# A change to a kernel

A Trainium2 kernel in raw Bass. Each change is traced through the code before it is run; then its result is given, and at the end why.

## The inputs

From the reference program:

~~~python
kernel_name = 'mk_dlrm_tower_d1_rec_r8_99ea77'
~~~

The reference program's inputs, by name, type and shape:

~~~text
r_dense_features: float32 [512, 128]
ids: int32 [512, 26]
tbl_0: float32 [1250, 128]
tbl_1: float32 [12500, 128]
tbl_2: float32 [1000, 128]
tbl_3: float32 [1000, 128]
tbl_4: float32 [1000, 128]
tbl_5: float32 [1250, 128]
tbl_6: float32 [12500, 128]
tbl_7: float32 [125000, 128]
tbl_8: float32 [12500, 128]
tbl_9: float32 [1000, 128]
tbl_10: float32 [1000, 128]
tbl_11: float32 [1250, 128]
tbl_12: float32 [12500, 128]
tbl_13: float32 [12500, 128]
tbl_14: float32 [1250, 128]
tbl_15: float32 [1250, 128]
tbl_16: float32 [1250, 128]
tbl_17: float32 [1000, 128]
tbl_18: float32 [1000, 128]
tbl_19: float32 [1250, 128]
tbl_20: float32 [1000, 128]
tbl_21: float32 [12500, 128]
tbl_22: float32 [1000, 128]
tbl_23: float32 [1250, 128]
tbl_24: float32 [1250, 128]
tbl_25: float32 [1250, 128]
W_top1: float32 [607, 512]
b_top1: float32 [512]
W_top2: float32 [512, 256]
b_top2: float32 [256]
W_top3: float32 [256, 1]
~~~

## The kernel

This version passes the check below.

~~~python
import concourse.bass as bass
from concourse import mybir
from contextlib import ExitStack
P = 128
B, D = 512, 128
TABLES = 26
F = TABLES + 1
TILES = B // P
S, Q = 4, 32
BLOCK = 32
PER_DMA = P // BLOCK
BLOCKS = B // BLOCK
R = P // BLOCK
E = Q // R
ONEHOT = [2, 3, 4, 9, 10, 17]
NOH = len(ONEHOT)
OH_ROWS, OH_CHUNKS = 1000, 8
OH_K = OH_ROWS // OH_CHUNKS
GATHERED = [t for t in range(TABLES) if t not in ONEHOT]
NGA = len(GATHERED)
SLOTS = [t + 1 for t in ONEHOT] + [0] + [t + 1 for t in GATHERED]
DENSE_SLOT = NOH
DMAS = NGA // PER_DMA
GATHER_SLOT = DENSE_SLOT + 1
PARTS = [(0, 2), (2, DMAS)]
ROW_BUFS = R
FP = 32
G1 = F - 1
PAIRS = F * (F - 1) // 2
PAIR_CHUNKS = 3
PC = PAIRS // PAIR_CHUNKS
H1, H2 = 512, 256
M1, M2 = H1 // P, H2 // P
QB = 4
GB = Q // QB
RAW_BUFS, PART_BUFS, OH_BUFS = 3, 2, 8
ACT_CHUNK = OH_CHUNKS - 1
HALF = OH_CHUNKS // 2
PACK = 5
STARTS = range(1, F - 1, PACK)
def rectangle(a):
    return [(f, g) for g in range(a, min(a + PACK, F)) for f in range(a)]
def diagonal(n):
    return [(a + i, a + i + n) for a in STARTS for i in range(PACK - n)]
PACKED = {}
ORDER = []
for part, members in ([(("rectangle", a), rectangle(a)) for a in (*STARTS, F - 1)]
                      + [(("diagonal", n), diagonal(n)) for n in range(1, PACK)]):
    PACKED[part] = len(ORDER)
    ORDER += members
assert len(ORDER) == len(set(ORDER)) == PAIRS
LATE = 14
def tower(nc, ids_gather, table_start, ids_oh, dense, tables, gather_tables, w1_dense, w1_pairs, b1, w2, b2, w3, y):
    f32, f32r, i32 = mybir.dt.float32, mybir.dt.float32r, mybir.dt.int32
    ALU, ACT = mybir.AluOpType, mybir.ActivationFunctionType
    with ExitStack() as ctx:
        def sb(name, shape, dt=f32):
            return ctx.enter_context(nc.sbuf_tensor(name, shape, dt))
        def sem(name):
            return ctx.enter_context(nc.semaphore(name))
        ids_sb = sb("ids_sb", [P, BLOCKS, DMAS], i32)
        start_sb = sb("start_sb", [P, DMAS], i32)
        index = sb("index", [P, BLOCKS * DMAS], i32)
        ids_rep = sb("ids_rep", [P, NOH, B], i32)
        dense_sb = sb("dense_sb", [P, TILES, D])
        rows = sb("rows", [P, ROW_BUFS, DMAS, D])
        feat = sb("feat", [P, TILES, Q, S, FP])
        ident = sb("ident", [P, P])
        row_no_i = sb("row_no_i", [P, OH_CHUNKS], i32)
        row_no = sb("row_no", [P, OH_CHUNKS])
        minus_row_no = sb("minus_row_no", [P, 1])
        distance = sb("distance", [P, B])
        raw = sb("raw", [P, RAW_BUFS, OH_CHUNKS, D])
        hi = sb("hi", [P, PART_BUFS, OH_CHUNKS, D], f32r)
        lo = sb("lo", [P, PART_BUFS, OH_CHUNKS, D], f32r)
        onehot = sb("onehot", [P, OH_BUFS, B], f32r)
        gram = sb("gram", [P, 2, Q, S, G1])
        turned = sb("turned", [P, G1, Q])
        packed = sb("packed", [P, PAIRS])
        pairsT = sb("pairsT", [PC, PAIR_CHUNKS, P])
        wd = sb("wd", [P, 2, H1])
        wds = sb("wds", [P, H1])
        wp = sb("wp", [PC, PAIR_CHUNKS, H1])
        w2_sb = sb("w2_sb", [P, M1, H2])
        w3_sb = sb("w3_sb", [P, M2])
        b1_sb = sb("b1_sb", [P, M1])
        b2_sb = sb("b2_sb", [P, M2])
        h1 = sb("h1", [P, M1, P])
        h2 = sb("h2", [P, M2, P])
        y_sb = sb("y_sb", [1, B])
        ps = [ctx.enter_context(nc.psum_tensor(f"ps{i}", [P, 512], f32)) for i in range(8)]
        ps_feat = ps[0:2]
        ps_gram = ps[2:6]
        ps_lookup = ps[4:6]
        ps_zt = ps[6]
        ps_mlp = ps[7]
        ids_landed, ids_oh_landed = sem("ids_landed"), [sem(f"ids_oh_landed{i}") for i in range(NOH)]
        dense_landed, w1_landed, w23_landed = sem("dense_landed"), sem("w1_landed"), sem("w23_landed")
        raw_landed = [sem(f"raw_landed{i}") for i in range(RAW_BUFS)]
        rows_landed = [[sem(f"rows_landed{h}_{j}") for j in range(len(PARTS))] for h in range(ROW_BUFS)]
        index_ready, dense_done, dense_out = sem("index_ready"), sem("dense_done"), sem("dense_out")
        distance_ready, onehot_ready_a = sem("distance_ready"), sem("onehot_ready_a")
        ident_ready, row_no_made, row_no_ready, pad_ready = (sem("ident_ready"), sem("row_no_made"),
                                                             sem("row_no_ready"), sem("pad_ready"))
        hi_ready, lo_ready, onehot_ready, onehot_used, lookup_out = (
            sem("hi_ready"), sem("lo_ready"), sem("onehot_ready"), sem("onehot_used"), sem("lookup_out"))
        feat_done, feat_out = sem("feat_done"), sem("feat_out")
        gram_done, gram_out_v, gram_out_a = sem("gram_done"), sem("gram_out_v"), sem("gram_out_a")
        turned_ready, packed_v, packed_a = sem("turned_ready"), sem("packed_v"), sem("packed_a")
        zt_done, zt_out, wds_ready = sem("zt_done"), sem("zt_out"), sem("wds_ready")
        h1a_done, h1b_done, h1a_out, h1b_out = sem("h1a_done"), sem("h1b_done"), sem("h1a_out"), sem("h1b_out")
        h2a_done, h2b_done, h2a_out, h2b_out = sem("h2a_done"), sem("h2b_done"), sem("h2a_out"), sem("h2b_out")
        y_done, y_out, y_stored = sem("y_done"), sem("y_out"), sem("y_stored")
        block = ctx.enter_context(nc.Block())
        @block.gpsimd
        def _(pool):
            pool.iota(row_no_i[:, :], pattern=[[1, OH_CHUNKS]], base=0,
                      channel_multiplier=OH_CHUNKS).then_inc(row_no_made, 1)
            pool.memset(ident[:, :], 0.0).then_inc(ident_ready, 1)
            pool.wait_ge(ident_ready, 1)
            pool.affine_select(out=ident[:, :], in_=ident[:, :], compare_op=ALU.not_equal, fill=1.0, base=0,
                               pattern=[[-1, P]], channel_multiplier=1).then_inc(ident_ready, 1)
            pool.wait_ge(index_ready, 1)
            def gather_tile(t):
                for slot in range(R):
                    if t:
                        pool.wait_ge(feat_done, (t - 1) * R * len(PARTS) + (slot + 1) * len(PARTS))
                    for j, (a, b) in enumerate(PARTS):
                        for m in range(a, b):
                            pool.indirect_dma_start(
                                out=rows[:, slot, m, :], out_offset=None, in_=gather_tables,
                                in_offset=bass.IndirectOffsetOnAxis(
                                    ap=index[:, (t * R + slot) * DMAS + m:(t * R + slot) * DMAS + m + 1], axis=0),
                            ).then_inc(rows_landed[slot][j], 16)
            for t in range(TILES):
                gather_tile(t)
        @block.sync
        def _(sp):
            def load_ids(i):
                sp.dma_start(ids_rep[:, i, :], ids_oh[i, :].partition_broadcast(P)).then_inc(ids_oh_landed[i], 16)
            def load_table(i):
                src = tables[ONEHOT[i]].rearrange("(p c) d -> p c d", c=OH_CHUNKS)
                for a, b in ((0, 112), (112, OH_K)):
                    sp.dma_start(raw[a:b, i % RAW_BUFS], src[a:b]).then_inc(raw_landed[i % RAW_BUFS], 16)
            load_table(0)
            load_ids(0)
            load_ids(1)
            load_table(1)
            sp.dma_start(dense_sb[:, :, :], dense.rearrange("(t p) d -> p t d", p=P)).then_inc(dense_landed, 16)
            load_ids(2)
            load_table(2)
            for i in range(RAW_BUFS, NOH):
                load_ids(i)
            for i in range(RAW_BUFS, NOH):
                sp.wait_ge(lo_ready, 2 * (i - RAW_BUFS + 1))
                load_table(i)
            sp.dma_start(wd[:, :, :], w1_dense.rearrange("(k p) n -> p k n", p=P)).then_inc(w1_landed, 16)
            sp.dma_start(wp[:, :, :], w1_pairs.rearrange("(k p) n -> p k n", p=PC)).then_inc(w1_landed, 16)
            sp.dma_start(b1_sb[:, :], b1).then_inc(w1_landed, 16)
            sp.dma_start(w2_sb[:, :, :], w2.rearrange("(k p) n -> p k n", p=P)).then_inc(w23_landed, 16)
            sp.dma_start(w3_sb[:, :], w3).then_inc(w23_landed, 16)
            sp.dma_start(b2_sb[:, :], b2).then_inc(w23_landed, 16)
            sp.wait_ge(y_out, TILES)
            sp.dma_start(y.rearrange("b o -> o b"), y_sb[:, :]).then_inc(y_stored, 16)
            sp.wait_ge(y_stored, 16)
        @block.scalar
        def _(act):
            act.dma_start(ids_sb[:, :, :], ids_gather).then_inc(ids_landed, 16)
            act.dma_start(start_sb[:, :], table_start).then_inc(ids_landed, 16)
            def high_part(i):
                act.wait_ge(raw_landed[i % RAW_BUFS], 32 * (i // RAW_BUFS + 1))
                if i >= PART_BUFS:
                    act.wait_ge(onehot_used, OH_CHUNKS * (i - PART_BUFS + 1))
                for c in (0, HALF):
                    nc.scalar.activation(hi[0:OH_K, i % PART_BUFS, c:c + HALF], raw[0:OH_K, i % RAW_BUFS, c:c + HALF],
                                         ACT.Copy).then_inc(hi_ready, 1)
            def lookup_evacuate(i):
                act.wait_ge(onehot_used, OH_CHUNKS * (i + 1))
                nc.scalar.activation(
                    feat[:, :, :, :, i].rearrange("d t (r e) s -> d (t r) s e", e=E),
                    ps_lookup[i % 2][:, :].rearrange("d (k s e) -> d k s e", s=S, e=E), ACT.Copy).then_inc(lookup_out, 1)
            def dense_evacuate():
                act.wait_ge(dense_done, 1)
                nc.scalar.activation(
                    feat[:, :, :, :, DENSE_SLOT].rearrange("d t (r e) s -> d (t r) s e", e=E),
                    ps_zt[:, :].rearrange("d (k s e) -> d k s e", s=S, e=E), ACT.Copy).then_inc(dense_out, 1)
            def one_hot(i):
                n = i * OH_CHUNKS + ACT_CHUNK
                if i == 0:
                    act.wait_ge(row_no_ready, 2)
                act.wait_ge(ids_oh_landed[i], 16)
                if n >= OH_BUFS:
                    act.wait_ge(onehot_used, n - OH_BUFS + 1)
                nc.scalar.activation(distance[0:OH_K, :], ids_rep[0:OH_K, i], ACT.Abs,
                                     bias=minus_row_no[0:OH_K, :]).then_inc(distance_ready, 1)
                act.wait_ge(distance_ready, i + 1)
                nc.scalar.activation(onehot[0:OH_K, n % OH_BUFS], distance[0:OH_K, :], ACT.Relu, bias=1.0,
                                     scale=-1.0).then_inc(onehot_ready_a, 1)
            def feat_evacuate(k):
                t, r = divmod(k, R)
                for j, (a, b) in enumerate(PARTS):
                    act.wait_ge(feat_done, k * len(PARTS) + j + 1)
                    first = GATHER_SLOT + a * PER_DMA
                    nc.scalar.activation(
                        feat[:, t, r * E:(r + 1) * E, :, first:first + (b - a) * PER_DMA].rearrange("d e s f -> d f s e"),
                        ps_feat[j][:, 0:(b - a) * P].rearrange("d (f s e) -> d f s e", s=S, e=E),
                        ACT.Copy).then_inc(feat_out, 1)
            def gram_evacuate(t, k):
                act.wait_ge(gram_done, t * GB + k + 1)
                if t >= 2:
                    act.wait_ge(turned_ready, 2 * (t - 1))
                nc.scalar.activation(gram[:, t % 2, k * QB:(k + 1) * QB].rearrange("p q s g -> p (q s g)"),
                                     ps_gram[k % 4][:, 0:QB * S * G1], ACT.Copy).then_inc(gram_out_a, 1)
            def pack(t, starts, last):
                for a in starts:
                    n = min(PACK, F - a)
                    at = PACKED["rectangle", a]
                    step = nc.scalar.activation(packed[:, at:at + n * a].rearrange("p (g f) -> p g f", f=a),
                                                turned[:, a - 1:a - 1 + n, 0:a], ACT.Copy)
                if last:
                    step.then_inc(packed_a, 1)
            def pack_tile(t):
                act.wait_ge(turned_ready, 2 * t + 1)
                if t:
                    act.wait_ge(zt_done, t)
                pack(t, [a for a in (*STARTS, F - 1) if a >= LATE], False)
                act.wait_ge(turned_ready, 2 * t + 2)
                pack(t, [a for a in STARTS if a < LATE], True)
            def h1_first_half(t):
                act.wait_ge(h1a_done, t + 1)
                if t == 0:
                    act.wait_ge(w1_landed, 48)
                for m in range(M1 // 2):
                    last = nc.scalar.activation(h1[:, m, :], ps_mlp[:, m * P:(m + 1) * P], ACT.Relu,
                                                bias=b1_sb[:, m:m + 1])
                last.then_inc(h1a_out, 1)
            def h2_first_half(t):
                act.wait_ge(h2a_done, t + 1)
                if t == 0:
                    act.wait_ge(w23_landed, 48)
                nc.scalar.activation(h2[:, 0, :], ps_mlp[:, 0:P], ACT.Relu, bias=b2_sb[:, 0:1]).then_inc(h2a_out, 1)
            high_part(0)
            high_part(1)
            for i in range(NOH):
                one_hot(i)
                lookup_evacuate(i)
                if i + 2 < NOH:
                    high_part(i + 2)
                if i == 0:
                    dense_evacuate()
                else:
                    feat_evacuate(i - 1)
            for t in range(TILES):
                if t:
                    feat_evacuate(t * R + 1)
                gram_evacuate(t, 0)
                gram_evacuate(t, 1)
                if t:
                    pack_tile(t - 1)
                    feat_evacuate(t * R + 2)
                gram_evacuate(t, 2)
                gram_evacuate(t, 3)
                if t:
                    h1_first_half(t - 1)
                    feat_evacuate(t * R + 3)
                    h2_first_half(t - 1)
                    if t + 1 < TILES:
                        feat_evacuate((t + 1) * R)
            pack_tile(TILES - 1)
            h1_first_half(TILES - 1)
            h2_first_half(TILES - 1)
        @block.vector
        def _(dve):
            def low_part(i, half):
                dve.wait_ge(hi_ready, 2 * i + half + 1)
                if i >= PART_BUFS:
                    dve.wait_ge(onehot_used, OH_CHUNKS * (i - PART_BUFS + 1))
                c = half * HALF
                nc.vector.tensor_tensor(lo[0:OH_K, i % PART_BUFS, c:c + HALF], raw[0:OH_K, i % RAW_BUFS, c:c + HALF],
                                        hi[0:OH_K, i % PART_BUFS, c:c + HALF].bitcast(f32),
                                        ALU.subtract).then_inc(lo_ready, 1)
            def one_hots(i, half):
                if half == 0:
                    dve.wait_ge(ids_oh_landed[i], 16)
                for c in range(half * HALF, (half + 1) * HALF):
                    if c == ACT_CHUNK:
                        continue
                    n = i * OH_CHUNKS + c
                    if n >= OH_BUFS:
                        dve.wait_ge(onehot_used, n - OH_BUFS + 1)
                    nc.vector.tensor_scalar(onehot[0:OH_K, n % OH_BUFS], ids_rep[0:OH_K, i],
                                            row_no[0:OH_K, c:c + 1], None, ALU.is_equal).then_inc(onehot_ready, 1)
            def gram_evacuate(t, k):
                dve.wait_ge(gram_done, t * GB + k + 1)
                nc.vector.tensor_copy(gram[:, t % 2, k * QB:(k + 1) * QB].rearrange("p q s g -> p (q s g)"),
                                      ps_gram[k % 4][:, 0:QB * S * G1]).then_inc(gram_out_v, 1)
            def turn(t):
                dve.wait_ge(gram_out_v, (t + 1) * GB // 2)
                dve.wait_ge(gram_out_a, (t + 1) * GB // 2)
                if t:
                    dve.wait_ge(packed_a, t)
                    dve.wait_ge(packed_v, t)
                for a, b in ((LATE, F), (1, LATE)):
                    for s in range(S):
                        last = nc.vector.transpose(
                            turned[s * Q:(s + 1) * Q, a - 1:b - 1, :],
                            gram[s * Q:(s + 1) * Q, t % 2, :, s, a - 1:b - 1].rearrange("p q g -> p g q"))
                    last.then_inc(turned_ready, 1)
            def pack_diagonals(t):
                dve.wait_ge(turned_ready, 2 * t + 2)
                if t:
                    dve.wait_ge(zt_done, t)
                for n in range(1, PACK):
                    at, k = PACKED["diagonal", n], PACK - n
                    last = nc.vector.tensor_copy(
                        packed[:, at:at + k * len(STARTS)].rearrange("p (k i) -> p k i", i=k),
                        bass.AP(tensor=turned, offset=(n * Q + 1), ap=[[G1 * Q, P], [PACK * Q + PACK, len(STARTS)], [Q + 1, k]]))
                last.then_inc(packed_v, 1)
            def zt_evacuate(t):
                dve.wait_ge(zt_done, t + 1)
                nc.vector.tensor_copy(pairsT[:, :, :], ps_zt[0:PC, 0:PAIR_CHUNKS * P]
                                      .rearrange("p (c b) -> p c b", b=P)).then_inc(zt_out, 1)
            def h1_second_half(t):
                dve.wait_ge(h1b_done, t + 1)
                for m in range(M1 // 2, M1):
                    k = m - M1 // 2
                    last = nc.vector.tensor_scalar(h1[:, m, :], ps_zt[:, k * P:(k + 1) * P], b1_sb[:, m:m + 1], 0.0,
                                                   ALU.add, ALU.max)
                last.then_inc(h1b_out, 1)
            def h2_second_half(t):
                dve.wait_ge(h2b_done, t + 1)
                if t == 0:
                    dve.wait_ge(w23_landed, 48)
                nc.vector.tensor_scalar(h2[:, 1, :], ps_zt[:, 0:P], b2_sb[:, 1:2], 0.0,
                                        ALU.add, ALU.max).then_inc(h2b_out, 1)
            def y_evacuate(t):
                dve.wait_ge(y_done, t + 1)
                nc.vector.tensor_copy(y_sb[0:1, t * P:(t + 1) * P].rearrange("o (r s e) -> o s r e", r=R, s=S),
                                      ps_mlp[0:1, 0:P].rearrange("o (s r e) -> o s r e", s=S, r=R)).then_inc(y_out, 1)
            dve.wait_ge(row_no_made, 1)
            nc.vector.tensor_copy(row_no[:, :], row_no_i[:, :]).then_inc(row_no_ready, 1)
            dve.wait_ge(row_no_ready, 1)
            nc.vector.tensor_scalar(minus_row_no[:, :], row_no[:, ACT_CHUNK:ACT_CHUNK + 1], -1.0, None,
                                    ALU.mult).then_inc(row_no_ready, 1)
            dve.wait_ge(ids_landed, 32)
            nc.vector.tensor_tensor(index[:, :].rearrange("p (k m) -> p k m", m=DMAS), ids_sb[:, :, :],
                                    start_sb[:, :].unsqueeze(1).to_broadcast([P, BLOCKS, DMAS]),
                                    ALU.add).then_inc(index_ready, 1)
            for i in range(NOH):
                if i == 1:
                    nc.vector.memset(feat[:, :, :, :, F:FP].rearrange("d t q s f -> d (t q s) f"),
                                     0.0).then_inc(pad_ready, 1)
                for half in range(2):
                    one_hots(i, half)
                    low_part(i, half)
            dve.wait_ge(w1_landed, 48)
            nc.vector.tensor_tensor(wds[:, :], wd[:, 0, :], wd[:, 1, :], ALU.add).then_inc(wds_ready, 1)
            for t in range(TILES):
                if t:
                    turn(t - 1)
                    if t >= 2:
                        y_evacuate(t - 2)
                    pack_diagonals(t - 1)
                    zt_evacuate(t - 1)
                gram_evacuate(t, 4)
                gram_evacuate(t, 5)
                if t:
                    h1_second_half(t - 1)
                    h2_second_half(t - 1)
                gram_evacuate(t, 6)
                gram_evacuate(t, 7)
            turn(TILES - 1)
            y_evacuate(TILES - 2)
            pack_diagonals(TILES - 1)
            zt_evacuate(TILES - 1)
            h1_second_half(TILES - 1)
            h2_second_half(TILES - 1)
            y_evacuate(TILES - 1)
        @block.tensor
        def _(pe):
            def lookup(i):
                if i >= 2:
                    pe.wait_ge(lookup_out, i - 1)
                for c in range(OH_CHUNKS):
                    if c % HALF == 0:
                        pe.wait_ge(hi_ready, 2 * i + c // HALF + 1)
                        pe.wait_ge(lo_ready, 2 * i + c // HALF + 1)
                    n = i * OH_CHUNKS + c
                    if c == ACT_CHUNK:
                        pe.wait_ge(onehot_ready_a, i + 1)
                    else:
                        pe.wait_ge(onehot_ready, i * (OH_CHUNKS - 1) + c + 1)
                    nc.tensor.matmul(ps_lookup[i % 2][:, :], hi[0:OH_K, i % PART_BUFS, c], onehot[0:OH_K, n % OH_BUFS],
                                     start=(c == 0), stop=False)
                    last = nc.tensor.matmul(ps_lookup[i % 2][:, :], lo[0:OH_K, i % PART_BUFS, c],
                                            onehot[0:OH_K, n % OH_BUFS], start=False, stop=(c == OH_CHUNKS - 1))
                    last.then_inc(onehot_used, 1)
            def dense_transpose():
                pe.wait_ge(dense_landed, 16)
                for t in range(TILES):
                    last = nc.tensor.transpose(ps_zt[:, t * P:(t + 1) * P], dense_sb[:, t, :], ident[:, :])
                last.then_inc(dense_done, 1)
            def feat_transpose(k):
                slot, use = k % ROW_BUFS, k // ROW_BUFS
                for j, (a, b) in enumerate(PARTS):
                    if k:
                        pe.wait_ge(feat_out, (k - 1) * len(PARTS) + j + 1)
                    pe.wait_ge(rows_landed[slot][j], 16 * (b - a) * (use + 1))
                    for m in range(a, b):
                        last = nc.tensor.transpose(ps_feat[j][:, (m - a) * P:(m - a + 1) * P], rows[:, slot, m, :],
                                                   ident[:, :])
                    last.then_inc(feat_done, 1)
            def gram_bank(t, k):
                half = GB // 2
                if k >= half:
                    pe.wait_ge(gram_out_a, t * half + k - half + 1)
                elif t:
                    pe.wait_ge(gram_out_v, (t - 1) * half + k + 1)
                for i in range(QB):
                    q = k * QB + i
                    last = nc.tensor.matmul(ps_gram[k % 4][:, i * S * G1:(i + 1) * S * G1],
                                            feat[:, t, q].rearrange("d s f -> d (s f)"), feat[:, t, q, :, 1:F],
                                            start=True, stop=True)
                last.then_inc(gram_done, 1)
            def zt_transpose(t):
                pe.wait_ge(packed_v, t + 1)
                pe.wait_ge(packed_a, t + 1)
                if t:
                    pe.wait_ge(h2b_out, t)
                for c in range(PAIR_CHUNKS):
                    last = nc.tensor.transpose(ps_zt[0:PC, c * P:(c + 1) * P], packed[:, c * PC:(c + 1) * PC],
                                               ident[:, :])
                last.then_inc(zt_done, 1)
            def layer1(t):
                if t == 0:
                    pe.wait_ge(wds_ready, 1)
                    pe.wait_ge(w1_landed, 48)
                pe.wait_ge(zt_out, t + 1)
                if t:
                    pe.wait_ge(y_out, t)
                dense_t = feat[:, t, :, :, DENSE_SLOT].rearrange("d q s -> d s q")
                for m in range(M1):
                    half, k = divmod(m, M1 // 2)
                    out = (ps_mlp, ps_zt)[half][:, k * P:(k + 1) * P]
                    nc.tensor.matmul(out, wds[:, m * P:(m + 1) * P], dense_t, start=True, stop=False)
                    for c in range(PAIR_CHUNKS):
                        last = nc.tensor.matmul(out, wp[:, c, m * P:(m + 1) * P], pairsT[:, c, :],
                                                start=False, stop=(c == PAIR_CHUNKS - 1))
                    if k == M1 // 2 - 1:
                        last.then_inc((h1a_done, h1b_done)[half], 1)
            def layer2(t):
                if t == 0:
                    pe.wait_ge(w23_landed, 48)
                pe.wait_ge(h1a_out, t + 1)
                for m in range(M2):
                    for c in range(M1):
                        if m == 0 and c == M1 // 2:
                            pe.wait_ge(h1b_out, t + 1)
                        last = nc.tensor.matmul((ps_mlp, ps_zt)[m][:, 0:P], w2_sb[:, c, m * P:(m + 1) * P], h1[:, c, :],
                                                start=(c == 0), stop=(c == M1 - 1))
                    last.then_inc((h2a_done, h2b_done)[m], 1)
            def layer3(t):
                pe.wait_ge(h2a_out, t + 1)
                pe.wait_ge(h2b_out, t + 1)
                for c in range(M2):
                    last = nc.tensor.matmul(ps_mlp[0:1, 0:P], w3_sb[:, c:c + 1], h2[:, c, :],
                                            start=(c == 0), stop=(c == M2 - 1))
                last.then_inc(y_done, 1)
            pe.wait_ge(ident_ready, 2)
            for i in range(NOH):
                lookup(i)
                if i == 0:
                    dense_transpose()
                else:
                    feat_transpose(i - 1)
            pe.wait_ge(pad_ready, 1)
            pe.wait_ge(dense_out, 1)
            pe.wait_ge(lookup_out, NOH)
            def gram_block(t, r):
                pe.wait_ge(feat_out, (t * R + r + 1) * len(PARTS))
                gram_bank(t, 2 * r)
                gram_bank(t, 2 * r + 1)
            for t in range(TILES):
                if t:
                    feat_transpose(t * R + 1)
                gram_block(t, 0)
                if t >= 2:
                    layer3(t - 2)
                if t:
                    feat_transpose(t * R + 2)
                gram_block(t, 1)
                if t:
                    zt_transpose(t - 1)
                gram_block(t, 2)
                if t:
                    layer1(t - 1)
                    feat_transpose(t * R + 3)
                    layer2(t - 1)
                gram_block(t, 3)
                if t and t + 1 < TILES:
                    feat_transpose((t + 1) * R)
            layer3(TILES - 2)
            zt_transpose(TILES - 1)
            layer1(TILES - 1)
            layer2(TILES - 1)
            layer3(TILES - 1)
def kernel(**inputs):
    import numpy as _np
    import concourse.bacc as _bacc
    from concourse import mybir as _mybir
    from concourse.bass_utils import run_bass_kernel_spmd as _run
    nc = _bacc.Bacc("TRN2", target_bir_lowering=False, num_devices=1)
    ids = _np.asarray(inputs["ids"])
    w1 = _np.asarray(inputs["W_top1"])
    reference_pair = {}
    for f in range(F):
        for g in range(f + 1, F):
            reference_pair[f, g] = len(reference_pair)
    order = [D + reference_pair[min(SLOTS[f], SLOTS[g]), max(SLOTS[f], SLOTS[g])] for f, g in ORDER]
    gathered = ids[:, GATHERED]
    starts = _np.cumsum([0] + [inputs[f"tbl_{i}"].shape[0] for i in GATHERED[:-1]]).astype(_np.int32)
    laid = {
        "ids_gather": gathered.reshape(BLOCKS, BLOCK, DMAS, PER_DMA).transpose(3, 1, 0, 2).reshape(P, BLOCKS, DMAS),
        "table_start": _np.repeat(starts.reshape(DMAS, PER_DMA).T, BLOCK, axis=0),
        "gather_tables": _np.concatenate([_np.asarray(inputs[f"tbl_{i}"]) for i in GATHERED], axis=0),
        "ids_oh": ids[:, ONEHOT].T,
        "dense": inputs["r_dense_features"],
        **{f"tbl_{i}": inputs[f"tbl_{i}"] for i in ONEHOT},
        "w1_dense": _np.concatenate([w1[0:D], w1[D + PAIRS:]], axis=0),
        "w1_pairs": w1[order],
        "b1": _np.asarray(inputs["b_top1"]).reshape(M1, P).T,
        "w2": inputs["W_top2"],
        "b2": _np.asarray(inputs["b_top2"]).reshape(M2, P).T,
        "w3": _np.asarray(inputs["W_top3"]).reshape(M2, P).T,
    }
    arrays, args = {}, {}
    for name, a in laid.items():
        a = _np.ascontiguousarray(a)
        arrays[f"in_{name}"] = a
        args[name] = nc.dram_tensor(f"in_{name}", a.shape, _mybir.dt.from_np(a.dtype), kind="ExternalInput").ap()
    args["tables"] = {i: args.pop(f"tbl_{i}") for i in ONEHOT}
    out = nc.dram_tensor("y", (B, 1), _mybir.dt.float32, kind="ExternalOutput").ap()
    tower(nc, y=out, **args)
    r = _run(nc, [arrays], core_ids=[0])
    return r.results[0]["y"]
~~~

## The check

Each version is built for the chip and then run in the instruction-level simulator with its race detector on. The run must end, and the outputs must be finite and agree with the reference within bounds. A version can fail by a data race, a semaphore race, a deadlock, NaN or inf, wrong values, a read of memory that it has not written, or a refusal by the build. The simulator fills memory that was never written with NaN and refuses most reads of bytes that still belong to an earlier tile. The race detector takes semaphore waits and drains, with what follows from them, as order. Queue order serves between TensorE's matmuls and transposes, except in the row-tile case below; on another engine it does not order a compute instruction's write after an earlier compute instruction's read, whatever the distance. It also counts as data races, when nothing orders them, two engines on one PSUM bank and 32-partition quadrant, reads included; two matmuls from different row tiles of one tiling mode into one bank and quadrant; and two Pool instructions in which different Q7 cores both read or both write the same 16 partitions, the cores being counted from each operand's start partition. A wait on an engine's compute instruction covers its earlier compute instructions. Most reads of SBUF or PSUM bytes last written under another tensor's name are refused, padding included.

## Change 1, to the kernel above

~~~diff
--- before.py
+++ after.py
@@ -32,7 +32,6 @@
 H1, H2 = 512, 256
 M1, M2 = H1 // P, H2 // P
 QB = 4
-GB = Q // QB
 RAW_BUFS, PART_BUFS, OH_BUFS = 3, 2, 8
 ACT_CHUNK = OH_CHUNKS - 1
 HALF = OH_CHUNKS // 2
@@ -50,7 +49,7 @@
     ORDER += members
 assert len(ORDER) == len(set(ORDER)) == PAIRS
 LATE = 14
-def tower(nc, ids_gather, table_start, ids_oh, dense, tables, gather_tables, w1_dense, w1_pairs, b1, w2, b2, w3, y):
+def tower(nc, ids_gather, ids_oh, dense, tables, gather_tables, w1_dense, w1_pairs, b1, w2, b2, w3, y):
     f32, f32r, i32 = mybir.dt.float32, mybir.dt.float32r, mybir.dt.int32
     ALU, ACT = mybir.AluOpType, mybir.ActivationFunctionType
     with ExitStack() as ctx:
@@ -58,8 +57,7 @@
             return ctx.enter_context(nc.sbuf_tensor(name, shape, dt))
         def sem(name):
             return ctx.enter_context(nc.semaphore(name))
-        ids_sb = sb("ids_sb", [P, BLOCKS, DMAS], i32)
-        start_sb = sb("start_sb", [P, DMAS], i32)
+        ids_sb = sb("ids_sb", [P, BLOCKS + 1, DMAS], i32)
         index = sb("index", [P, BLOCKS * DMAS], i32)
         ids_rep = sb("ids_rep", [P, NOH, B], i32)
         dense_sb = sb("dense_sb", [P, TILES, D])
@@ -74,7 +72,7 @@
         hi = sb("hi", [P, PART_BUFS, OH_CHUNKS, D], f32r)
         lo = sb("lo", [P, PART_BUFS, OH_CHUNKS, D], f32r)
         onehot = sb("onehot", [P, OH_BUFS, B], f32r)
-        gram = sb("gram", [P, 2, Q, S, G1])
+        gram = sb("gram", [P, 2, Q, G1])
         turned = sb("turned", [P, G1, Q])
         packed = sb("packed", [P, PAIRS])
         pairsT = sb("pairsT", [PC, PAIR_CHUNKS, P])
@@ -88,12 +86,13 @@
         h1 = sb("h1", [P, M1, P])
         h2 = sb("h2", [P, M2, P])
         y_sb = sb("y_sb", [1, B])
-        ps = [ctx.enter_context(nc.psum_tensor(f"ps{i}", [P, 512], f32)) for i in range(8)]
-        ps_feat = ps[0:2]
-        ps_gram = ps[2:6]
-        ps_lookup = ps[4:6]
-        ps_zt = ps[6]
-        ps_mlp = ps[7]
+        BANK = 512
+        ps = ctx.enter_context(nc.psum_tensor("ps", [P, 8, BANK], f32))
+        ps_feat = [ps[:, 0], ps[:, 1]]
+        ps_gram = [ps[:, 2:4], ps[:, 4:6]]
+        ps_lookup = [ps[:, 4], ps[:, 5]]
+        ps_zt = ps[:, 6]
+        ps_mlp = ps[:, 7]
         ids_landed, ids_oh_landed = sem("ids_landed"), [sem(f"ids_oh_landed{i}") for i in range(NOH)]
         dense_landed, w1_landed, w23_landed = sem("dense_landed"), sem("w1_landed"), sem("w23_landed")
         raw_landed = [sem(f"raw_landed{i}") for i in range(RAW_BUFS)]
@@ -111,6 +110,11 @@
         h1a_done, h1b_done, h1a_out, h1b_out = sem("h1a_done"), sem("h1b_done"), sem("h1a_out"), sem("h1b_out")
         h2a_done, h2b_done, h2a_out, h2b_out = sem("h2a_done"), sem("h2b_done"), sem("h2a_out"), sem("h2b_out")
         y_done, y_out, y_stored = sem("y_done"), sem("y_out"), sem("y_stored")
+        def product_block(r, s):
+            products = ps_gram[r % 2][:, :, 0:QB * S * G1].rearrange("p k (i s g) -> p k i s g", s=S, g=G1)
+            return products[s * Q:(s + 1) * Q, :, :, s, :]
+        def gram_block(t, r, s):
+            return gram[s * Q:(s + 1) * Q, t % 2, r * E:(r + 1) * E, :].rearrange("p (k i) g -> p k i g", i=QB)
         block = ctx.enter_context(nc.Block())
         @block.gpsimd
         def _(pool):
@@ -136,6 +140,7 @@
                 gather_tile(t)
         @block.sync
         def _(sp):
+            sp.dma_start(ids_sb[:, :, :], ids_gather).then_inc(ids_landed, 16)
             def load_ids(i):
                 sp.dma_start(ids_rep[:, i, :], ids_oh[i, :].partition_broadcast(P)).then_inc(ids_oh_landed[i], 16)
             def load_table(i):
@@ -165,8 +170,6 @@
             sp.wait_ge(y_stored, 16)
         @block.scalar
         def _(act):
-            act.dma_start(ids_sb[:, :, :], ids_gather).then_inc(ids_landed, 16)
-            act.dma_start(start_sb[:, :], table_start).then_inc(ids_landed, 16)
             def high_part(i):
                 act.wait_ge(raw_landed[i % RAW_BUFS], 32 * (i // RAW_BUFS + 1))
                 if i >= PART_BUFS:
@@ -205,12 +208,13 @@
                         feat[:, t, r * E:(r + 1) * E, :, first:first + (b - a) * PER_DMA].rearrange("d e s f -> d f s e"),
                         ps_feat[j][:, 0:(b - a) * P].rearrange("d (f s e) -> d f s e", s=S, e=E),
                         ACT.Copy).then_inc(feat_out, 1)
-            def gram_evacuate(t, k):
-                act.wait_ge(gram_done, t * GB + k + 1)
+            def gram_evacuate(t, r):
+                act.wait_ge(gram_done, t * R + r + 1)
                 if t >= 2:
                     act.wait_ge(turned_ready, 2 * (t - 1))
-                nc.scalar.activation(gram[:, t % 2, k * QB:(k + 1) * QB].rearrange("p q s g -> p (q s g)"),
-                                     ps_gram[k % 4][:, 0:QB * S * G1], ACT.Copy).then_inc(gram_out_a, 1)
+                for s in range(S // 2):
+                    last = nc.scalar.activation(gram_block(t, r, s), product_block(r, s), ACT.Copy)
+                last.then_inc(gram_out_a, 1)
             def pack(t, starts, last):
                 for a in starts:
                     n = min(PACK, F - a)
@@ -250,23 +254,32 @@
                     dense_evacuate()
                 else:
                     feat_evacuate(i - 1)
-            for t in range(TILES):
-                if t:
-                    feat_evacuate(t * R + 1)
+            for r in range(R):
+                gram_evacuate(0, r)
+            for t in range(1, TILES - 1):
+                feat_evacuate(t * R + 1)
                 gram_evacuate(t, 0)
+                pack_tile(t - 1)
+                feat_evacuate(t * R + 2)
+                h1_first_half(t - 1)
                 gram_evacuate(t, 1)
-                if t:
-                    pack_tile(t - 1)
-                    feat_evacuate(t * R + 2)
+                h2_first_half(t - 1)
+                feat_evacuate(t * R + 3)
                 gram_evacuate(t, 2)
+                feat_evacuate((t + 1) * R)
                 gram_evacuate(t, 3)
-                if t:
-                    h1_first_half(t - 1)
-                    feat_evacuate(t * R + 3)
-                    h2_first_half(t - 1)
-                    if t + 1 < TILES:
-                        feat_evacuate((t + 1) * R)
-            pack_tile(TILES - 1)
+            t = TILES - 1
+            gram_evacuate(t, 0)
+            pack_tile(t - 1)
+            h1_first_half(t - 1)
+            feat_evacuate(t * R + 1)
+            h2_first_half(t - 1)
+            gram_evacuate(t, 1)
+            feat_evacuate(t * R + 2)
+            gram_evacuate(t, 2)
+            feat_evacuate(t * R + 3)
+            gram_evacuate(t, 3)
+            pack_tile(t)
             h1_first_half(TILES - 1)
             h2_first_half(TILES - 1)
         @block.vector
@@ -290,22 +303,20 @@
                         dve.wait_ge(onehot_used, n - OH_BUFS + 1)
                     nc.vector.tensor_scalar(onehot[0:OH_K, n % OH_BUFS], ids_rep[0:OH_K, i],
                                             row_no[0:OH_K, c:c + 1], None, ALU.is_equal).then_inc(onehot_ready, 1)
-            def gram_evacuate(t, k):
-                dve.wait_ge(gram_done, t * GB + k + 1)
-                nc.vector.tensor_copy(gram[:, t % 2, k * QB:(k + 1) * QB].rearrange("p q s g -> p (q s g)"),
-                                      ps_gram[k % 4][:, 0:QB * S * G1]).then_inc(gram_out_v, 1)
+            def gram_evacuate(t, r):
+                dve.wait_ge(gram_done, t * R + r + 1)
+                for s in range(S // 2, S):
+                    last = nc.vector.tensor_copy(gram_block(t, r, s), product_block(r, s))
+                last.then_inc(gram_out_v, 1)
             def turn(t):
-                dve.wait_ge(gram_out_v, (t + 1) * GB // 2)
-                dve.wait_ge(gram_out_a, (t + 1) * GB // 2)
+                dve.wait_ge(gram_out_v, (t + 1) * R)
+                dve.wait_ge(gram_out_a, (t + 1) * R)
                 if t:
                     dve.wait_ge(packed_a, t)
                     dve.wait_ge(packed_v, t)
                 for a, b in ((LATE, F), (1, LATE)):
-                    for s in range(S):
-                        last = nc.vector.transpose(
-                            turned[s * Q:(s + 1) * Q, a - 1:b - 1, :],
-                            gram[s * Q:(s + 1) * Q, t % 2, :, s, a - 1:b - 1].rearrange("p q g -> p g q"))
-                    last.then_inc(turned_ready, 1)
+                    nc.vector.transpose(turned[:, a - 1:b - 1, :], gram[:, t % 2, :, a - 1:b - 1]
+                                        .rearrange("p q g -> p g q")).then_inc(turned_ready, 1)
             def pack_diagonals(t):
                 dve.wait_ge(turned_ready, 2 * t + 2)
                 if t:
@@ -314,7 +325,8 @@
                     at, k = PACKED["diagonal", n], PACK - n
                     last = nc.vector.tensor_copy(
                         packed[:, at:at + k * len(STARTS)].rearrange("p (k i) -> p k i", i=k),
-                        bass.AP(tensor=turned, offset=(n * Q + 1), ap=[[G1 * Q, P], [PACK * Q + PACK, len(STARTS)], [Q + 1, k]]))
+                        bass.AP(tensor=turned, offset=n * Q + 1,
+                                ap=[[G1 * Q, P], [PACK * (Q + 1), len(STARTS)], [Q + 1, k]]))
                 last.then_inc(packed_v, 1)
             def zt_evacuate(t):
                 dve.wait_ge(zt_done, t + 1)
@@ -342,14 +354,12 @@
             dve.wait_ge(row_no_ready, 1)
             nc.vector.tensor_scalar(minus_row_no[:, :], row_no[:, ACT_CHUNK:ACT_CHUNK + 1], -1.0, None,
                                     ALU.mult).then_inc(row_no_ready, 1)
-            dve.wait_ge(ids_landed, 32)
-            nc.vector.tensor_tensor(index[:, :].rearrange("p (k m) -> p k m", m=DMAS), ids_sb[:, :, :],
-                                    start_sb[:, :].unsqueeze(1).to_broadcast([P, BLOCKS, DMAS]),
+            dve.wait_ge(ids_landed, 16)
+            nc.vector.tensor_tensor(index[:, :].rearrange("p (k m) -> p k m", m=DMAS), ids_sb[:, 0:BLOCKS, :],
+                                    ids_sb[:, BLOCKS:BLOCKS + 1, :].to_broadcast([P, BLOCKS, DMAS]),
                                     ALU.add).then_inc(index_ready, 1)
+            nc.vector.memset(feat[:, :, :, :, F:FP].rearrange("d t q s f -> d (t q s) f"), 0.0).then_inc(pad_ready, 1)
             for i in range(NOH):
-                if i == 1:
-                    nc.vector.memset(feat[:, :, :, :, F:FP].rearrange("d t q s f -> d (t q s) f"),
-                                     0.0).then_inc(pad_ready, 1)
                 for half in range(2):
                     one_hots(i, half)
                     low_part(i, half)
@@ -358,19 +368,23 @@
             for t in range(TILES):
                 if t:
                     turn(t - 1)
-                    if t >= 2:
-                        y_evacuate(t - 2)
                     pack_diagonals(t - 1)
+                gram_evacuate(t, 0)
+                if t:
                     zt_evacuate(t - 1)
-                gram_evacuate(t, 4)
-                gram_evacuate(t, 5)
-                if t:
                     h1_second_half(t - 1)
+                if t == TILES - 1:
                     h2_second_half(t - 1)
-                gram_evacuate(t, 6)
-                gram_evacuate(t, 7)
+                gram_evacuate(t, 1)
+                if t and t < TILES - 1:
+                    h2_second_half(t - 1)
+                if t == TILES - 1:
+                    y_evacuate(t - 1)
+                gram_evacuate(t, 2)
+                if t and t < TILES - 1:
+                    y_evacuate(t - 1)
+                gram_evacuate(t, 3)
             turn(TILES - 1)
-            y_evacuate(TILES - 2)
             pack_diagonals(TILES - 1)
             zt_evacuate(TILES - 1)
             h1_second_half(TILES - 1)
@@ -410,15 +424,15 @@
                         last = nc.tensor.transpose(ps_feat[j][:, (m - a) * P:(m - a + 1) * P], rows[:, slot, m, :],
                                                    ident[:, :])
                     last.then_inc(feat_done, 1)
-            def gram_bank(t, k):
-                half = GB // 2
-                if k >= half:
-                    pe.wait_ge(gram_out_a, t * half + k - half + 1)
-                elif t:
-                    pe.wait_ge(gram_out_v, (t - 1) * half + k + 1)
-                for i in range(QB):
-                    q = k * QB + i
-                    last = nc.tensor.matmul(ps_gram[k % 4][:, i * S * G1:(i + 1) * S * G1],
+            def gram_products(t, r):
+                pe.wait_ge(feat_out, (t * R + r + 1) * len(PARTS))
+                if t * R + r >= 2:
+                    pe.wait_ge(gram_out_v, t * R + r - 1)
+                    pe.wait_ge(gram_out_a, t * R + r - 1)
+                for e in range(E):
+                    q = r * E + e
+                    bank, i = divmod(e, QB)
+                    last = nc.tensor.matmul(ps_gram[r % 2][:, bank, i * S * G1:(i + 1) * S * G1],
                                             feat[:, t, q].rearrange("d s f -> d (s f)"), feat[:, t, q, :, 1:F],
                                             start=True, stop=True)
                 last.then_inc(gram_done, 1)
@@ -476,31 +490,35 @@
             pe.wait_ge(pad_ready, 1)
             pe.wait_ge(dense_out, 1)
             pe.wait_ge(lookup_out, NOH)
-            def gram_block(t, r):
-                pe.wait_ge(feat_out, (t * R + r + 1) * len(PARTS))
-                gram_bank(t, 2 * r)
-                gram_bank(t, 2 * r + 1)
-            for t in range(TILES):
-                if t:
-                    feat_transpose(t * R + 1)
-                gram_block(t, 0)
-                if t >= 2:
-                    layer3(t - 2)
-                if t:
-                    feat_transpose(t * R + 2)
-                gram_block(t, 1)
-                if t:
-                    zt_transpose(t - 1)
-                gram_block(t, 2)
-                if t:
-                    layer1(t - 1)
-                    feat_transpose(t * R + 3)
-                    layer2(t - 1)
-                gram_block(t, 3)
-                if t and t + 1 < TILES:
-                    feat_transpose((t + 1) * R)
-            layer3(TILES - 2)
-            zt_transpose(TILES - 1)
+            for r in range(R):
+                gram_products(0, r)
+            feat_transpose(R)
+            for t in range(1, TILES - 1):
+                feat_transpose(t * R + 1)
+                gram_products(t, 0)
+                zt_transpose(t - 1)
+                feat_transpose(t * R + 2)
+                layer1(t - 1)
+                gram_products(t, 1)
+                layer2(t - 1)
+                feat_transpose(t * R + 3)
+                gram_products(t, 2)
+                layer3(t - 1)
+                feat_transpose((t + 1) * R)
+                gram_products(t, 3)
+            t = TILES - 1
+            gram_products(t, 0)
+            zt_transpose(t - 1)
+            layer1(t - 1)
+            feat_transpose(t * R + 1)
+            layer2(t - 1)
+            gram_products(t, 1)
+            feat_transpose(t * R + 2)
+            layer3(t - 1)
+            gram_products(t, 2)
+            feat_transpose(t * R + 3)
+            gram_products(t, 3)
+            zt_transpose(t)
             layer1(TILES - 1)
             layer2(TILES - 1)
             layer3(TILES - 1)
@@ -520,8 +538,9 @@
     gathered = ids[:, GATHERED]
     starts = _np.cumsum([0] + [inputs[f"tbl_{i}"].shape[0] for i in GATHERED[:-1]]).astype(_np.int32)
     laid = {
-        "ids_gather": gathered.reshape(BLOCKS, BLOCK, DMAS, PER_DMA).transpose(3, 1, 0, 2).reshape(P, BLOCKS, DMAS),
-        "table_start": _np.repeat(starts.reshape(DMAS, PER_DMA).T, BLOCK, axis=0),
+        "ids_gather": _np.concatenate([
+            gathered.reshape(BLOCKS, BLOCK, DMAS, PER_DMA).transpose(3, 1, 0, 2).reshape(P, BLOCKS, DMAS),
+            _np.repeat(starts.reshape(DMAS, PER_DMA).T, BLOCK, axis=0)[:, None, :]], axis=1),
         "gather_tables": _np.concatenate([_np.asarray(inputs[f"tbl_{i}"]) for i in GATHERED], axis=0),
         "ids_oh": ids[:, ONEHOT].T,
         "dense": inputs["r_dense_features"],
~~~

### Trace

1. The hunks in order.
- `GB` and `table_start` go. `ids_sb` grows to [P, 5, 5], and `start_sb` goes.
- `gram` shrinks to [P, 2, Q, G1].
- PSUM becomes one tensor `ps` [P, 8, 512]: feat banks 0-1, gram pairs 2-3 and 4-5, lookup 4 and 5, zt 6, mlp 7.
- New helpers are `product_block` and `gram_block`.
- The ids DMA moves from the ACT queue to SP, as one transfer counting 16.
- `gram_evacuate` on ACT takes s=0,1 and on DVE takes s=2,3, one increment per r.
- The ACT, DVE and PE tile schedules are rewritten.
- `turn` uses 128-partition transposes; the diagonal AP is respelled; the pad memset moves earlier.
- `gram_bank` becomes `gram_products`. The host concatenates the table starts onto the ids.

2. Ids. The host array is [128, 4, 5] joined with [128, 1, 5] on axis 1, which is [128, 5, 5] and matches the tile. `dve.wait_ge(ids_landed, 16)` matches one DMA. Rows 0..3 are ids and row 4 is the broadcast start. The only writer is that DMA, so this closes.

3. Gram products. Eight matmuls per r: `divmod(e, QB)` gives bank 0..1 and i 0..3, with columns up to 416 of 512. Each output stays in one bank, and each group is a single start/stop matmul, so clearing bits loses nothing. With n = t*R+r, the wait is for n-1 on both counters, which is the evacuation of n-2, the last user of that pair. For n=1 (banks 4-5) `pe.wait_ge(lookup_out, NOH)` covers the lookup reads.

4. Do ACT and DVE collide on a bank? ACT reads partitions 0-63 and DVE 64-127, in 32-partition slices. The Trainium skill's PSUM page states that different quadrants of one bank may be accessed together. Operands are [32, 2, 4, 26] in PSUM and the same split in `gram`, with starts 0/32/64/96. Legal and disjoint.

5. `turn`. It waits for 4(t+1) on both counters, so all four quadrants have been written. The Trainium skill's VectorE page describes transposes as independent 32×32 blocks, so partition s*32+f, column q goes to s*32+q, column f, as four slices did. Reuse of `gram[t%2]`: ACT waits `turned_ready` 2(t-1). DVE passes `pack_diagonals(t-1)`, which waits 2t. Ordered. `PACK * (Q + 1)` is 165, the same as 160+5.

6. Dense-layer banks. `zt_transpose(t)` waits `h2b_out` t; `layer1(t)` waits `zt_out` t+1 and `y_out` t; `layer2` waits `h1a_out` and then `h1b_out` before it touches bank 6; `layer3` waits both h2 counters. DVE order at t=1: evacuation 0, zt, h1b, evacuation 1, h2b, evacuation 2, y, evacuation 3. PE order: products 0, zt, layer1, products 1, layer2, products 2, layer3, products 3. Of the gram evacuations, products (1,2) need (1,0) only. No cycle shows.

7. Feature transposes: which k does PE issue? The prologue is untouched: `for i in range(NOH): lookup(i)`, then `feat_transpose(i - 1)` for i=1..5, so k=0,1,2,3,4. NOH is 6. The new schedule then has `for r in range(R): gram_products(0, r)` and `feat_transpose(R)`, which is k=4 again. The loop continues with 5,6,7,8; 9..12; then 13,14,15. So k=4 is issued twice on PE.

8. ACT: the prologue evacuates k=0..4, then `gram_evacuate(0, r)`, then `feat_evacuate(5)`. No second evacuation of 4 exists. Is the prologue perhaps altered in the diff? The PE hunk offsets are +14 on both sides of it, and `feat_evacuate(i - 1)` is plain context on ACT. It is unaltered.

9. What the second k=4 does. Its waits are `feat_out` ≥ 7 and 8 and `rows_landed[0][j]` at use 1, all already met. It rewrites banks 0 and 1. Is that ordered after evacuation 4? `gram_products(0, 2)` waited `gram_out_a` ≥ 1, and that ACT instruction follows `feat_evacuate(4)`, so this write is ordered.

10. Its reads of `rows[:, 0]` are another matter. Pool's tile 2, slot 0 waits `feat_done` ≥ (2-1)*8 + 2 = 10. The first pass over k=0..4 already brings `feat_done` to 10. So the gather for k=8 may write `rows[:, 0, m]` while the second k=4 transpose reads it. The repeat's increments are 11 and 12, which that wait does not need, and its `rows_landed` wait does not require the k=8 gather either. Neither direction is ordered.

11. The count also shifts. `feat_evacuate(5)` waits `feat_done` ≥ 4*... with k=5: 5*2+0+1 = 11, which the repeated k=4 meets. ACT may then read bank 0 with tile k=4's data, while PE's `feat_transpose(5)` waits only `feat_out` ≥ 9 (evacuation 4) and writes bank 0. The PE write and ACT read of one bank and quadrant are unordered. The shift of two persists: evacuation 6, part 0 waits 13, which the real k=5 part 0 supplies. Every later evacuation is one tile behind, so values would be wrong too. PE's `feat_out` waits are still satisfied, so nothing hangs.

12. Remaining: the earlier pad memset touches columns 27..31 only, which no evacuation writes (the last gathered slot is 26); PE waits `pad_ready`. The single `ps` tensor fills exactly 16 KiB per partition.

13. Weighing: the repeated `feat_transpose(R)` leaves the gather into `rows` slot 0 unordered against PE's read, and ACT's evacuation of k=5 unordered against PE's write of banks 0-1. Both follow from semaphore counts on any schedule, and the detector should meet them before any output comparison. Wrong values come second. The forecast is a data race.

Verdict before the run: it fails with a data race (chance of passing: 4 in 100).

### Result

The version failed with a data race.

~~~text
RaceCondition: Single-core race (core 0)
READ(rows) without proper synchronization with prior op WRITE(rows) that updates rows_landed0_0 to 80, but this READ only waited on rows_landed0_0 >= 64. The prior op is SDMA packets on SWDGE queue 0 (qPoolDynamic) engines 0,1,2,3,4,5,6,7,8,9,10,11,12,13,14,15 (#40 on engine 0).
Prior Instruction I-186 :  PL DMACopy out=[dt.float32@rows_set:[[2560, 128], [1, 128]]] in=[dt.float32@in_gather_tables_set:[[128, 215500], [1, 128]], dt.int32@index_set+40:[[80, 128], [1, 1]], R[Pool_last_index_184]] queue=qPoolDynamic mode=Copy oob_is_err=True cce_op=AluOpType.bypass single_packet=False ant_dge_precooked=False  update:S[rows_landed0_0]+=16
Current Instruction I-1114 :  PE Matmult wait:S[rows_landed0_0]>=64 out=[dt.float32@ps_set:[[4096, 128], [1, 128]]] in=[dt.float32@ident_set:[[128, 128], [1, 128]], dt.float32@rows_set:[[2560, 128], [1, 128]]] start_tensor_calc=True stop_tensor_calc=True is_transpose=True tile_size=(128, 128) tile_position=(0, 0) 
  Fi
~~~

## Trying a fix

Steps 7 and 10 found this. The read waiting `rows_landed0_0` >= 64 is the repeated k=4 transpose on `rows`; the write raising it to 80 is the first of the two k=8 gathers, released by `feat_done` >= 10. The repair removes PE's extra `feat_transpose(R)`, since the prologue already issues k=4.

~~~diff
--- before.py
+++ after.py
@@ -493,5 +493,4 @@
             for r in range(R):
                 gram_products(0, r)
-            feat_transpose(R)
             for t in range(1, TILES - 1):
                 feat_transpose(t * R + 1)
~~~

PE then issues k=0..15 once each, so `feat_done` ends at 32 and the gather's wait for 10 and ACT's wait for 11 regain their meaning. Recounting the new schedules gives products waiting on evacuation n-2, feature transposes on evacuation k-1, and bank 6 and 7 hand-offs with no cycle. The remaining risk is a fault hidden in the 128-partition transposes or the quadrant evacuations, which this run did not judge by values. Chance of passing: 90 in 100.

The patched version passed the check.

Block k=8 has five gathers, not two; two of them update `rows_landed0_0`, and the message names the first. The run confirms that removing the repeat closes the race, and the simulator passed the values too; the patched version was not run on a chip. The patch cures the fault and gives up no part of the change. Dropping k=4 from PE's prologue instead would need ACT's `feat_evacuate(4)` moved as well: ACT reaches it before `gram_evacuate(0, 0)`, on which `gram_products(0, 2)` waits.

## Why change 1 failed

The rule, from the check and the message, is that semaphore waits or drains, or what follows from them, must order the pair. Before the change PE read `rows` once for each k, so Pool's wait on `feat_done` covered the last read of the slot.

By the code, a chip could also give wrong results (not run): `feat_evacuate(5)` waits for 11 and 12, which the repeat supplies, so ACT may read k=4's banks. It may also meet PE's write there, which the Trainium skill's PSUM page says raises `PSUM_COLLISION`.

The trace in hindsight. The forecast was right. Steps 7 and 10 decided it.

Step 11 is false in "Every later evacuation is one tile behind": the two extra increments are worth one k, a 32-row block, and four blocks make a 128-row tile. They let an evacuation start one k early, while whether it sees old or new data depends on timing.

Step 11's second fault, ACT reading banks 0 and 1 against `feat_transpose(5)`, follows from the counts 11 and 9, but the message does not name it. The patched version lacks it, since the repeat is gone.

Steps 1 and 2 miscount the ids: `BLOCKS` is 512 // 32 = 16, so `ids_sb` is [P, 17, 5], the host joins [128, 16, 5] with [128, 1, 5], rows 0..15 are ids and row 16 is the start. Their conclusion, that the host array matches the tile, still holds.

To carry over. When a software-pipelined schedule is peeled into prologue, loop and tail, list every index each engine issues across all of them. A repeated call can read a buffer already released for refill, and it shifts every later wait on its counting semaphore.
